# A change to a kernel

A Trainium2 kernel in raw Bass. Each change is traced through the code before it is run; then its result is given, and at the end why.

## The inputs

From the reference program:

~~~python
kernel_name = 'mk_cond_seq_d2_seqx_r8_58cd03'
~~~

The reference program's inputs, by name, type and shape:

~~~text
x: float32 [2, 512, 128]
cond_1024: float32 [2, 128]
L0_cond_ln1_g: float32 [128]
L0_cond_ln1_b: float32 [128]
L0_cond_ln2_g: float32 [128]
L0_cond_ln2_b: float32 [128]
L0_cond_ada_w: float32 [128, 768]
L0_cond_ada_b: float32 [768]
L0_cond_grid_wq: float32 [128, 128]
L0_cond_grid_wk: float32 [128, 128]
L0_cond_grid_wv: float32 [128, 128]
L0_cond_grid_wo: float32 [128, 128]
L0_cond_reg_wq: float32 [128, 128]
L0_cond_reg_wk: float32 [128, 128]
L0_cond_reg_wv: float32 [128, 128]
L0_cond_reg_wo: float32 [128, 128]
L0_cond_ent_wq: float32 [128, 128]
L0_cond_ent_wk: float32 [128, 128]
L0_cond_ent_wv: float32 [128, 128]
L0_cond_ent_wo: float32 [128, 128]
L0_cond_sem_wq: float32 [128, 128]
L0_cond_sem_wk: float32 [128, 128]
L0_cond_sem_wv: float32 [128, 128]
L0_cond_sem_wo: float32 [128, 128]
L0_cond_fus_wg: float32 [512, 4]
L0_cond_fus_bg: float32 [4]
L0_cond_fus_wo: float32 [128, 128]
L0_cond_ffn_w1: float32 [128, 512]
L0_cond_ffn_w2: float32 [512, 128]
L0_cond_ffn_w3: float32 [128, 512]
L1_cond_norm_g: float32 [128]
L1_cond_norm_b: float32 [128]
L1_cond_Wq: float32 [128, 128]
L1_cond_bq: float32 [128]
L1_cond_Wk: float32 [128, 128]
L1_cond_bk: float32 [128]
L1_cond_Wv: float32 [128, 128]
L1_cond_bv: float32 [128]
L1_cond_emb_W: float32 [128, 256]
L1_cond_emb_b: float32 [256]
L1_cond_sn_g: float32 [128]
L1_cond_sn_b: float32 [128]
L1_cond_out_W: float32 [128, 128]
L1_cond_out_b: float32 [128]
~~~

## The kernel

This version passes the check below. Parts that the changes do not touch are left out, as marked.

~~~python
from contextlib import ExitStack
import concourse.bass as bass
from concourse import mybir
F32 = mybir.dt.float32
BF16 = mybir.dt.bfloat16
ALU = mybir.AluOpType
ACT = mybir.ActivationFunctionType
AX = mybir.AxisListType
P = 128
B, S, D = 2, 512, 128
T = B * S
NT = T // P
QT = S // P
H, DH = 16, 8
G = 4
NG = H // G
F = 512
FT = F // P
# ... lines 19 to 41 stand in the diff
            return ctx.enter_context(nc.sbuf_tensor(name, shape, dt))
        def sem(name):
            return ctx.enter_context(nc.semaphore(name))
        qk_dram = [[nc.dram_tensor(f"qk_{t}{s}", [B * NG, G, DH, TERMS, S], BF16).ap() for s in "kq"] for t in "gs"]
        x_sb = sb("x_sb", [P, NT, D])
        pa = sb("pa", [P, A_END])
# ... lines 48 to 55 stand in the diff
        vb = sb("vb", [P, 4, QT, G, VW])
        prod = sb("prod", [P, 5 * NT * D])
        parts_mem = sb("parts", [P, 4, 3, B, S], BF16)
        kv = sb("kv", [P, 5, 2, NT, D])
        ql = sb("ql", [P, 2, NT, D])
        o_sb = sb("o_sb", [P, 2, QT, B * NG + 1, G * DH])
# ... lines 62 to 68 stand in the diff
        bst = sb("bst", [P, NT, 6])
        rstd = sb("rstd", [P, 4, NT])
# ... lines 71 to 77 left out
        ls = sb("ls", [P, 5 * NT * H])
        lsm = sb("lsm", [P, 2, NT * H])
        wop = sb("wop", [P, B, 4, D + 4])
        a_buf = parts_mem[:, :, :, :, :].rearrange("p a b c d -> p (a b c d)")[:, 0:8192].bitcast(F32) \
# ... lines 82 to 85 left out
        pv = prod[:, :].rearrange("p (n t d) -> p n t d", n=5, t=NT)
        o_loc = pv[:, 1:4:2]
        woT_sb = oev[:, :].rearrange("p (i c) -> p i c", i=4)
# ... lines 89 to 95 stand in the diff
        th = kvf[:, 4096:5120].rearrange("p (n s) -> p n s", n=2)
        hv = kvf[:, 5120:6144].rearrange("p (n s) -> p n s", n=2)
# ... lines 98 to 116 left out
        OUT_BANKS = ((0, 1, 7), (2, 3, 4), (0, 1, 6), (0, 1, 7))
        OW = D + 4
        LAST = ((0, 1, 7), (2, 3, 4))
        ps = ctx.enter_context(nc.psum_tensor("ps", [P, 8, 512], F32))
        def bank(i):
            return ps[:, i, :]
        names = """warm_in warmed x0_in x1_in pa_in wqk_in wb_in wo_in wc_in rw_in cst_in grid0_out sem0_out
# ... lines 124 to 129 left out
          var3 rstd3 xh3_ready xT3 nx3 qv_mm k_mm q_max qv_ready q_exp k_max k_exp kt_mm kt_sb ctx_mm ctx_sb qT qT_sb
          yl_mm var4 rstd4 xh4_ready xT4 h4 h4_tanh u4 z_mm o_ready gb_ready""".split()
# ... lines 132 to 138 stand in the diff
                count[0] += 1
                ins.then_inc(s, 1)
                eng.wait_ge(s, count[0])
# ... lines 142 to 145 left out
        def _(sp):
            xs = x.rearrange("b (t p) d -> b p t d", p=P)
            sp.dma_start(x_sb[:, 0:QT, :], xs[0]).then_inc(sm["x0_in"], 16)
            sp.dma_start(pa[:, :], pk_a).then_inc(sm["pa_in"], 16)
            sp.dma_start(x_sb[:, QT:NT, :], xs[1]).then_inc(sm["x1_in"], 16)
            sp.dma_start(wb[:, 0:512], pk_b[:, 0:512]).then_inc(sm["wqk_in"], 16)
# ... lines 152 to 159 stand in the diff
            def parts_out(i):
                b, n = i // 4, i % 4
                ty, side = n // 2, n % 2
                dst = qk_dram[ty][side].rearrange("(b g) h d j q -> b (g h d) j q", b=B)[b]
                runs = ((5, 1, 0), (3, 2, 0), (0, 3, 0)) if side else ((0, 3, 0), (3, 2, 1), (5, 1, 2))
                for k, (j0, c, first) in enumerate(runs):
                    sp.wait_ge(sm[f"part{k + 1}"], i + 1)
                    src = parts_mem[:, n, first:first + (c if side else 1), b, :]
                    sp.dma_start(dst[:, j0:j0 + c, :], src if side else src.broadcast_to([P, c, S])) \
# ... lines 169 to 183 stand in the diff
                    far = P - 1 - edge
                    end = (NT - 1) * (edge > 0)
                    for dst, src in ((kv[to:to + BULK, slot], kv[at:at + BULK, 1]),
                                     (kv[to + BULK:to + P - 1, slot], kv[at + BULK:at + P - 1, 1]),
                                     (kv[edge:edge + 1, slot, :, tile_to:tile_to + NT - 1],
                                      kv[far:far + 1, 1, :, tile_at:tile_at + NT - 1]),
                                     (kv[edge:edge + 1, slot, :, end], kv[edge:edge + 1, 1, :, end])):
# ... lines 191 to 197 stand in the diff
            sp.wait_ge(qk_out[1][0], OUTS)
            load(1, 0)
            for i in range(4, 8):
# ... lines 201 to 221 stand in the diff
                sp.dma_start(dst[:, pair], x_sb[:, 2 * pair:2 * pair + 2, :]).then_inc(sm["out_done"], 16)
            sp.wait_ge(sm["out_done"], 16 * (NT // 2))
        @block.gpsimd
        def _(gp):
            link = chainer(gp, sm["gp_chain"])
            link(gp.memset(mhalf[:, :], -0.5))
            def inv_std(k, eps, t0, t1, var, ready):
                gp.wait_ge(*var)
                link(gp.tensor_scalar(rstd[:, k, t0:t1], mv[:, k, t0:t1, 1], eps, None, ALU.add))
                gp.tensor_tensor(rstd[:, k, t0:t1], rstd[:, k, t0:t1], mhalf[:, t0:t1], ALU.pow).then_inc(ready, 1)
            for b in range(B):
                inv_std(0, 1e-6, QT * b, QT * (b + 1), (sm["var1"], b + 1), sm["rstd1"])
            gp.memset(vb[:, :, :, :, :], 1.0).then_inc(sm["ones_set"], 1)
            gp.wait_ge(sm["nx_ready"], 2)
# ... lines 236 to 249 stand in the diff
                ins = gp.tensor_tensor(pv[:, n], kv[:, n, 0], ql[:, 0 if n < 3 else 1], ALU.mult)
            link(ins)
            pg = prod[:, :].rearrange("p (g d) -> p g d", d=DH)
            link(gp.tensor_tensor(pg[:, :, 0:4], pg[:, :, 0:4], pg[:, :, 4:8], ALU.add))
            link(gp.tensor_tensor(pg[:, :, 0:2], pg[:, :, 0:2], pg[:, :, 2:4], ALU.add))
# ... lines 255 to 284 stand in the diff
            link(gp.tensor_tensor(cgb, cond, rw[:, R_OB:R_OB + P].unsqueeze(1).broadcast_to([P, B, D]), ALU.mult))
            for b in range(B):
                inv_std(1, 1e-6, QT * b, QT * (b + 1), (sm["var2"], b + 1), sm["rstd2"])
            for b in range(B):
                inv_std(2, 1e-5, QT * b, QT * (b + 1), (sm["var3"], b + 1), sm["rstd3"])
                t = slice(QT * b, QT * (b + 1))
                gp.wait_ge(sm["x2_done"], b + 1)
# ... lines 292 to 295 left out
        def max_evac(act, step, par):
            act.wait_ge(sm["mt_ready"], step + 1)
            act.activation(mrow[:, par, :], bank(7)[0:3 * G, 0:S // 2].bitcast(BF16), ACT.Copy).then_inc(sm["mt_evac"], 1)
        @block.scalar
        def _(act):
            link = chainer(act, sm["act_chain"])
            act.sem_inc(sm["st_free"], 2)
# ... lines 303 to 320 left out
            for t in range(NT):
                act.wait_ge(sm["tok_mm"], t + 1)
                bk = bank(2 + t % 4)
# ... lines 324 to 332 left out
            for j in range(NT, 3 * NT):
                act.wait_ge(sm["tok_mm"], j + 1)
                src = bank(2 + j % 4)
                if j < 2 * NT:
                    dst = kv[:, 1:4:2, :, j - NT, :]
                    act.activation(dst, src.rearrange("p (n a d) -> p n a d", n=2, a=2), ACT.Copy).then_inc(sm["tok_act"], 1)
# ... lines 339 to 341 left out
                if j == 15:
                    max_evac(act, 0, 0)
            def o_evac(n):
# ... lines 345 to 377 stand in the diff
                act.activation(nT[:, b, :], bank((5, 0)[b]), ACT.Identity, scale=ga[:, 1, b:b + 1],
# ... lines 379 to 393 left out
            def q_exp(b):
                act.wait_ge(sm["q_max"], b + 1)
                qb = q_sb[:, QT * b:QT * (b + 1), :]
                act.activation(qb, qb, ACT.Exp).then_inc(sm["q_exp"], 1)
# ... lines 398 to 444 left out
        def _(dve):
            link = chainer(dve, sm["dve_chain"])
# ... lines 447 to 461 left out
            dve.tensor_copy(silb[:, :, :], sil[:, 2, :].unsqueeze(2).broadcast_to([P, B, P])).then_inc(sm["silb_ready"], 1)
# ... lines 463 to 475 left out
            dve.tensor_tensor(ba[:, :, :], ba[:, :, :], ada[:, 3:6, :], ALU.add).then_inc(sm["ga_ready"], 1)
# ... lines 477 to 480 left out
            dve.tensor_scalar(gr[:, :, D:2 * D], gr[:, :, D:2 * D], 0.5, None, ALU.mult).then_inc(sm["gr_ready"], 1)
            for i in range(9):
                if i < 8:
# ... lines 484 to 487 left out
                    dve.scalar_tensor_tensor(resid[i % 3], bank(4 + n), SCALE if n % 2 else 1.0, parts_mem[:, n, 0, b, :],
                                             ALU.mult, ALU.subtract).then_inc(sm["resid1"], 1)
                if i >= 1:
                    b, n = (i - 1) // 4, (i - 1) % 4
                    dve.wait_ge(sm["resid1"], i)
# ... lines 493 to 519 stand in the diff
                dve.reciprocal(orec[:, :].unsqueeze(2), t7[:, :, DH:DH + 1]).then_inc(sm["o_rec"], 1)
# ... lines 521 to 527 stand in the diff
                i, n, bk = ((0, 3, 6), (3, 1, 7))[k // 3]
                src = bank(bk)[:, 0:n * (D + 4)].rearrange("p (i c) -> p i c", i=n)
# ... lines 530 to 538 left out
                if k == 5:
                    ins.then_inc(sm["fold_sb"], 1)
                    dve.wait_ge(sm["fold_sb"], 1)
# ... lines 542 to 576 stand in the diff
                dve.wait_ge(sm["p_mm"], 2 * (k + 1))
# ... lines 578 to 586 left out
            def x1_pair(k):
                g = gate[:, k]
                dve.wait_ge(sm["gate_exp"], k + 1)
# ... lines 590 to 592 left out
                for m in range(8):
# ... lines 594 to 597 left out
                    src = bank(OUT_BANKS[k][j])[:, OW * i:OW * i + D] if i < 3 else \
# ... lines 599 to 608 left out
            def xhat(k, b, src, var, inv, ready):
                dve.wait_ge(inv, b + 1)
                dve.wait_ge(var, b + 1)
                for t in range(QT):
                    normalise(k, QT * b + t, xh[:, QT * b + t, :], src[:, t, :]).then_inc(ready, 1)
# ... lines 614 to 619 left out
            def stats2(b):
                dve.wait_ge(sm["x1_step"], 16 * (b + 1))
# ... lines 622 to 634 stand in the diff
                dve.scalar_tensor_tensor(hv[:, n % 2], th[:, n % 2], 1.0, bank(2 + 2 * (n % 2)), ALU.add, ALU.mult) \
# ... lines 636 to 638 left out
                dve.tensor_tensor(u_sb[:, f, b, :], hv[:, n % 2], bank(3 + 2 * (n % 2)), ALU.mult).then_inc(sm["u_ready"], 1)
            def x2(b):
# ... lines 641 to 644 left out
                dve.tensor_tensor(tiles(b), tiles(b), hb, ALU.add).then_inc(sm["x2_done"], 1)
# ... lines 646 to 649 left out
            def k_max(b):
# ... lines 651 to 654 left out
                dve.tensor_tensor(k[:, 2:3], pa[:, C_BK:C_BK + 1], k[:, 1:2], ALU.subtract).then_inc(sm["k_max"], 1)
# ... lines 656 to 748 left out
        def _(pe):
            pe.sem_inc(sm["ot_ready"], 1)
            pe.sem_inc(sm["a_free"], 2)
# ... lines 752 to 778 left out
            def token_product(j, halves=(0, 1)):
                dst = bank(2 + j % 4)
# ... lines 781 to 791 left out
                side, c = (nxb, 512 * (1 + j // NT)) if j < 2 * NT else (nxs, 1280)
# ... lines 793 to 816 left out
            def fold():
                pe.wait_ge(sm["woT_sb"], 1)
                for i in range(4):
                    dst = bank(6 + i // 3)[:, (D + 4) * (i % 3):(D + 4) * (i % 3 + 1)]
                    pe.matmul(dst[:, 0:D], woT_sb[:, i, :], wc[:, W_FWO:W_FWO + D], start=True, stop=True)
# ... lines 822 to 849 stand in the diff
                    ins = pe.matmul(bank(6)[VW * h:VW * (h + 1), q], vb[:, u, kt, h, :],
                                    a_buf[:, kt % 2, h, q], start=kt == 0 and half == 0, stop=kt == QT - 1 and half == 1)
# ... lines 852 to 869 stand in the diff
            pe.wait_ge(sm["gr_ready"], 1)
# ... lines 871 to 877 stand in the diff
                    if step == 0 and r == 7:
# ... lines 879 to 889 stand in the diff
                    pe.wait_ge(sm["loc_out"], 1)
                    pe.wait_ge(sm["s_max"], 16 * STEPS)
                elif t == QT:
                    pe.wait_ge(sm["o_norm"], STEPS + 1)
                elif t not in (1, QT + 1):
                    pe.wait_ge(sm["oT_sb"], t - 1)
                def tile(ty):
                    first = b * NG + 1
                    return o_sb[:, ty, q, first:first + NG, :].rearrange("p g c -> p (g c)")
                srcs = [tile(0), o_loc[:, 0, t, :], o_loc[:, 1, t, :], tile(1)]
                for i, src in enumerate(srcs):
                    ins = pe.transpose(bank((t % 2, 5 + t % 2 * 2)[b])[:, P * i:P * (i + 1)], src, ident)
                ins.then_inc(sm["oT"], 1)
            def out_product(t):
                k, j = t // 2, t % 2
                pe.wait_ge(sm["oT_sb"], (QT, QT, NT, NT)[k])
                if k == 0:
                    pe.wait_ge(sm["o_norm"], STEPS)
                elif k >= 2:
                    pe.wait_ge(sm["x1_step"], 8 if k == 2 else 24)
                    pe.wait_ge(sm["o_evac"], STEPS + 1)
                for i in range(4):
                    bk, c = (OUT_BANKS[k][j], OW * i) if i < 3 else (OUT_BANKS[k][2], OW * j)
# ... lines 913 to 960 stand in the diff
                if n >= 2:
# ... lines 962 to 1017 left out
            def xT2(b):
                pe.wait_ge(sm["oT_sb"], NT)
# ... lines 1020 to 1022 left out
            def xT4(b):
# ... lines 1024 to 1030 stand in the diff
            pe.wait_ge(sm["x1_step"], 8)
            pe.wait_ge(sm["o_evac"], STEPS + 1)
# ... lines 1033 to 1037 left out
            pe.wait_ge(sm["oT_sb"], NT)
# ... lines 1039 to 1087 left out
def _constants():
    import numpy as np
# ... lines 1090 to 1097 stand in the diff
        kside[3 * t + 1] = -s * at
        kside[3 * t + 2] = s
# ... lines 1100 to 1115 stand in the diff
        if t % QT == 0:
# ... lines 1117 to 1124 stand in the diff
    from concourse.bass_utils import run_bass_kernel_spmd as run
# ... lines 1126 to 1132 stand in the diff
    cond = a["cond_1024"]
    cols = np.stack([l0["ln1_g"], l0["ln2_g"], l1["sn_g"], l0["ln1_b"], l0["ln2_b"], l1["sn_b"], l1["norm_g"], l1["norm_b"],
                     l1["bk"], cond[0], cond[1], block(ab, 1), block(ab, 4), block(eb, 0), block(ab, 0), block(ab, 3),
                     block(eb, 1)], 1)
    pk_a = np.concatenate([cols, block(aw, 1), block(aw, 4), block(ew, 0), block(aw, 0), block(aw, 3), block(ew, 1),
                           block(aw, 2), block(aw, 5), eye, hmask, lmask], 1)
    pk_b = np.concatenate([l0["grid_wk"], l0["grid_wq"], l0["sem_wk"], l0["sem_wq"],
# ... lines 1140 to 1142 left out
    w2 = l0["ffn_w2"].reshape(FT, P, D).transpose(1, 0, 2).reshape(P, FT * D)
    pk_c = np.concatenate([l0["grid_wo"], l0["reg_wo"], l0["ent_wo"], l0["sem_wo"], l0["fus_wo"], fwg,
# ... lines 1145 to 1151 stand in the diff
    args.append(nc.dram_tensor("out", (B, S, D), F32, kind="ExternalOutput").ap())
    program(nc, *args)
    r = run(nc, [arrays], core_ids=[0])
    return r.results[0]["out"]
~~~

## The check

Each version is built for the chip and then run in the instruction-level simulator with its race detector on. The run must end, and the outputs must be finite and agree with the reference within bounds. A version can fail by a data race, a semaphore race, a deadlock, NaN or inf, wrong values, a read of memory that it has not written, or a refusal by the build. The simulator fills memory that was never written with NaN and refuses most reads of bytes that still belong to an earlier tile. The race detector takes semaphore waits and drains, with what follows from them, as order. Queue order serves between TensorE's matmuls and transposes, except in the row-tile case below; on another engine it does not order a compute instruction's write after an earlier compute instruction's read, whatever the distance. It also counts as data races, when nothing orders them, two engines on one PSUM bank and 32-partition quadrant, reads included; two matmuls from different row tiles of one tiling mode into one bank and quadrant; and two Pool instructions in which different Q7 cores both read or both write the same 16 partitions, the cores being counted from each operand's start partition. A wait on an engine's compute instruction covers its earlier compute instructions. Most reads of SBUF or PSUM bytes last written under another tensor's name are refused, padding included.

## Change 1, to the kernel above

~~~diff
--- before.py
+++ after.py
@@ -19,23 +19,27 @@
 SCALE = 1.0 / DH ** 0.5
 TERMS = 6
 DATA = TERMS * DH
-MROW = 64
+HALF = P // 2
+BIAS = 3 * QT
+MROW = DATA + BIAS
+PARTS = 3
+CROWS = HALF - DATA
 OUTS = 16 * 2 * 3
-LOADS = 16 * (2 + 1)
-ROWS = MROW + 3 * G
+LOADS = 16 * 2 * 2
 STEPS = 2 * B * NG
 VW = 32
 WARM = 20
-LOOPED = STEPS // 4 - 1
 T_AT = (5, 7, 9, 11)
 O_AT = (6, 7)
 BULK = 112
+HEADS = (1, 0, 3, 2)
+LOC_SOFT = 3
 C_GAIN, C_BIAS, C_NG, C_NB, C_BK, C_COND, C_ADA, C_END = 0, 3, 6, 7, 8, 9, 11, 17
 A_W, A_GW, A_ID, A_HM, A_LM, A_END = (C_END + n for n in (0, 768, 1024, 1152, 1280, 1304))
 R_G, R_BQ, R_BV, R_OB, R_COND, R_FB, R_END = 0, 256, 384, 512, 640, 896, 900
 W_WO, W_FWO, W_FWG, W_W1, W_W3, W_W2, W_QV, W_K, W_OUT, W_END = (
     0, 512, 640, 656, 1168, 1680, 2192, 2448, 2576, 2704)
-def program(nc, x, pk_a, pk_b, pk_c, rows, cst_bf, stk_c, stk_o, out):
+def program(nc, x, pk_a, pk_b, pk_c, rows, cst_bf, stk_c, out):
     ctx = ExitStack()
     with ctx:
         def sb(name, shape, dt=F32):
@@ -48,8 +52,8 @@
         wb = sb("wb", [P, 1536])
         wc = sb("wc", [P, W_END])
         rw = sb("rw", [P, R_END])
-        cb = sb("cb", [P, 2 * P], BF16)
-        stk = sb("stk", [ROWS, 4, 2, G, S], BF16)
+        cb = sb("cb", [P, 6 * P], BF16)
+        stk = sb("stk", [P, 4, 2, G // 2, S], BF16)
         nxb = sb("nx", [P, B, S])
         nxs = sb("nxs", [P, B, S])
         vc = sb("vc", [P, 2, B * NG, QT, G * DH])
@@ -62,7 +66,7 @@
         oev = sb("oev", [P, S])
         mneg = sb("mneg", [P, 2, G * QT])
         mres = sb("mres", [P, 2, G * QT])
-        mprt = sb("mprt", [P, 2, QT, 3, G], BF16)
+        mprt = sb("mprt", [P, 2, QT, G, PARTS], BF16)
         mrow = sb("mrow", [G * 3, 2, S], BF16)
         orec = sb("orec", [P, QT * G])
         mv = sb("mv", [P, 4, NT, 2])
@@ -89,7 +93,11 @@
         ident = pa[:, A_ID:A_ID + P]
         hmask = pa[:, A_HM:A_HM + P]
         lmask = pa[:, A_LM:A_LM + 3 * NT]
-        ident_b, diag_b = cb[:, 0:P], cb[:, P:2 * P]
+        ident_b = cb[:, 0:P]
+        def ident_h(half, f):
+            return cb[HALF * half:HALF * (half + 1), P * (2 + f):P * (3 + f)]
+        def diag_h(half, f):
+            return cb[HALF * half:HALF * (half + 1), P * (4 + f):P * (5 + f)]
         oT_sb = kvf[:, 0:2048].rearrange("p (n i c) -> p n i c", n=QT, i=4)
         xh = kvf[:, 2048:3072].rearrange("p (t d) -> p t d", t=NT)
         nT = kvf[:, 3072:4096].rearrange("p (b s) -> p b s", b=B)
@@ -132,7 +140,7 @@
         sm = {n: sem(n) for n in names}
         load_done = [sem(f"load_done{u}") for u in range(4)]
         v_done = [sem(f"v_done{u}") for u in range(4)]
-        m_done = [sem(f"m_done{u}") for u in range(4)]
+        m_done = [[sem(f"m_done{u}_{p}") for p in range(2)] for u in range(4)]
         def chainer(eng, s):
             count = [0]
             def link(ins):
@@ -152,8 +160,8 @@
             sp.dma_start(rw[:, :], rows).then_inc(sm["rw_in"], 16)
             sp.dma_start(wb[:, 512:1536], pk_b[:, 512:1536]).then_inc(sm["wb_in"], 16)
             stk_r = stk[:, :, :, :, :].rearrange("r a b c d -> r (a b c d)")
-            sp.dma_start(stk_r[DATA:MROW, :], stk_c).then_inc(sm["cst_in"], 16)
-            sp.dma_start(stk_r[MROW:ROWS, :], stk_o).then_inc(sm["cst_in"], 16)
+            for half in range(2):
+                sp.dma_start(stk_r[HALF * half + DATA:HALF * (half + 1), :], stk_c).then_inc(sm["cst_in"], 16)
             sp.dma_start(cb[:, :], cst_bf).then_inc(sm["cst_in"], 16)
             sp.dma_start(wc[:, 0:W_W1], pk_c[:, 0:W_W1]).then_inc(sm["wo_in"], 16)
             sp.dma_start(wc[:, W_W1:W_END], pk_c[:, W_W1:W_END]).then_inc(sm["wc_in"], 16)
@@ -169,15 +177,17 @@
                         .then_inc(qk_out[ty][b], 16)
             def load(u, bg):
                 for side in range(2):
-                    src = qk_dram[u % 2][side].rearrange("n h d j q -> n (d j) h q")
-                    sp.dma_start(stk[0:DATA, u, side, :, :], src[bass.ds(bg, 1)].rearrange("o r h q -> (o r) h q")) \
-                        .then_inc(load_done[u], 16)
-                sp.dma_start(stk[MROW:ROWS, u, 1, :, :].rearrange("r h q -> r (h q)"), stk_o[:, G * S:2 * G * S]) \
-                    .then_inc(load_done[u], 16)
-            def max_rows(step, u):
+                    src = qk_dram[u % 2][side].rearrange("n (p s) d j q -> n s (d j) p q", s=2)
+                    for half in range(2):
+                        sp.dma_start(stk[HALF * half:HALF * half + DATA, u, side, :, :], src[bg, half]) \
+                            .then_inc(load_done[u], 16)
+            def max_rows(step):
+                u = step % 4
                 sp.wait_ge(sm["mt_evac"], step + 1)
-                sp.dma_start(stk[MROW:ROWS, u, 1, :, :],
-                             mrow[:, u % 2, :].unsqueeze(1).broadcast_to([3 * G, G, S])).then_inc(m_done[u], 16)
+                for h in HEADS:
+                    at = HALF * (h % 2) + MROW
+                    sp.dma_start(stk[at:at + PARTS, u, 1, h // 2, :],
+                                 mrow[PARTS * h:PARTS * (h + 1), u % 2, :]).then_inc(m_done[u][h // 2], 16)
             def neighbours():
                 sp.wait_ge(sm["tok_act"], 3 * NT)
                 for slot, to, at, edge, tile_to, tile_at in ((0, 1, 0, 0, 1, 0), (2, 0, 1, P - 1, 0, 1)):
@@ -191,7 +201,6 @@
                         sp.dma_start(dst, src).then_inc(sm["kv_moved"], 16)
             for i in range(3):
                 parts_out(i)
-            sp.wait_ge(sm["cst_in"], 48)
             sp.wait_ge(qk_out[0][0], OUTS)
             load(0, 0)
             parts_out(3)
@@ -201,21 +210,16 @@
                 parts_out(i)
             for u in range(2, 4):
                 load(u, 1)
-            max_rows(0, 0)
+            max_rows(0)
             neighbours()
             for ty in range(2):
                 sp.wait_ge(qk_out[ty][1], OUTS)
-            def steps(it, last):
-                for u in range(4):
-                    n = 4 * it + u
-                    if not (last and u == 3):
-                        max_rows(n + 1, (u + 1) % 4)
-                    if not last:
-                        sp.wait_ge(sm["a_free"], 2 + 4 * (n + 1))
-                        load(u, 2 * (it + 1) + u // 2)
-            with sp.Fori(0, LOOPED) as it:
-                steps(it, False)
-            steps(LOOPED, True)
+            for n in range(STEPS):
+                if n + 1 < STEPS:
+                    max_rows(n + 1)
+                if n + 4 < STEPS:
+                    sp.wait_ge(sm["a_free"], 2 + 4 * (n + 1))
+                    load(n % 4, (n + 4) // 2)
             for pair in range(NT // 2):
                 sp.wait_ge(sm["o_ready"], pair + 1)
                 dst = out.rearrange("b (n t p) d -> p (b n) t d", n=2, p=P)
@@ -236,14 +240,30 @@
             for par in range(2):
                 gp.tensor_copy(nxs[:, :, par::2], nxb[:, :, 1 - par::2]).then_inc(sm["nxs_ready"], 1)
             l5 = ls[:, :].rearrange("p (n c) -> p n c", n=5)
-            def spread_v(u, bg):
-                gp.tensor_copy(vb[:, u, :, :, 0:DH].rearrange("p k h (o c) -> p o k h c", o=1),
-                               vc[:, u % 2, bass.ds(bg, 1)].rearrange("p o k (h c) -> p o k h c", h=G)) \
-                    .then_inc(v_done[u], 1)
+            def spread_v(n):
+                u, bg = n % 4, n // 2
+                gp.tensor_copy(vb[:, u, :, :, 0:DH].rearrange("p k h c -> p k h c"),
+                               vc[:, u % 2, bg].rearrange("p k (h c) -> p k h c", h=G)).then_inc(v_done[u], 1)
+            def split(step):
+                par = step % 2
+                m = mneg[:, par, :].rearrange("p (q h) -> p q h", h=G)
+                r = mres[:, par, :].rearrange("p (q h) -> p q h", h=G)
+                gp.wait_ge(sm["s_max"], 16 * (step + 1))
+                if step >= 2:
+                    gp.wait_ge(sm["mt_ready"], step - 1)
+                gp.tensor_copy(mprt[:, par, :, :, 0], m).then_inc(sm["split_step"], 1)
+                gp.wait_ge(sm["split_step"], 3 * step + 1)
+                gp.tensor_tensor(r, m, mprt[:, par, :, :, 0], ALU.subtract).then_inc(sm["split_step"], 1)
+                gp.wait_ge(sm["split_step"], 3 * step + 2)
+                gp.tensor_copy(mprt[:, par, :, :, 1], r).then_inc(sm["split_step"], 1)
+                gp.wait_ge(sm["split_step"], 3 * step + 3)
+                gp.tensor_tensor(mprt[:, par, :, :, 2], r, mprt[:, par, :, :, 1], ALU.subtract).then_inc(sm["m_split"], 1)
             gp.wait_ge(sm["ones_set"], 1)
             gp.wait_ge(sm["tok_act"], 2 * NT)
-            for u in range(4):
-                spread_v(u, u // 2)
+            for n in range(4):
+                spread_v(n)
+            split(0)
+            split(1)
             gp.wait_ge(sm["tok_act"], 4 * NT)
             gp.wait_ge(sm["kv_moved"], 16 * 8)
             for n in range(5):
@@ -255,30 +275,43 @@
             link(gp.tensor_tensor(ls[:, :].unsqueeze(2), pg[:, :, 0:1], pg[:, :, 1:2], ALU.add))
             lr = ls[:, 0:3 * NT * H].rearrange("p (n h) -> p n h", h=H)
             gp.tensor_tensor(lr, lr, lmask.unsqueeze(2).broadcast_to([P, 3 * NT, H]), ALU.add).then_inc(sm["loc_scores"], 1)
-            with gp.Fori(0, LOOPED) as it:
-                for u in range(4):
-                    gp.wait_ge(sm["a_free"], 2 + 4 * (4 * it + u + 1))
-                    spread_v(u, 2 * (it + 1) + u // 2)
-            gp.wait_ge(sm["loc_max"], 1)
-            gp.tensor_tensor(l5[:, 0:3, :], l5[:, 0:3, :], lsm[:, 0:1, :].broadcast_to([P, 3, NT * H]), ALU.subtract)
-            gp.tensor_tensor(l5[:, 3:5, :], l5[:, 3:5, :], lsm[:, 1:2, :].broadcast_to([P, 2, NT * H]), ALU.subtract) \
-                .then_inc(sm["loc_soft"], 1)
-            gp.wait_ge(sm["loc_exp"], 1)
-            link(gp.tensor_tensor(lsm[:, :, :], l5[:, 0:4:3, :], l5[:, 1:5:3, :], ALU.add))
-            gp.tensor_tensor(lsm[:, 0, :], lsm[:, 0, :], l5[:, 2, :], ALU.add).then_inc(sm["loc_sum"], 1)
-            for n in range(5):
+            def local_weights(n):
                 w = ls[:, n * NT * H:(n + 1) * NT * H].unsqueeze(2).broadcast_to([P, NT * H, DH])
-                ins = gp.tensor_tensor(pv[:, n].rearrange("p t (h d) -> p (t h) d", d=DH),
-                                       kv[:, n, 1].rearrange("p t (h d) -> p (t h) d", d=DH), w, ALU.mult)
-            link(ins)
-            link(gp.tensor_tensor(pv[:, 0], pv[:, 0], pv[:, 1], ALU.add))
-            gp.tensor_tensor(o_loc[:, 0], pv[:, 0], pv[:, 2], ALU.add)
-            link(gp.tensor_tensor(o_loc[:, 1], pv[:, 3], pv[:, 4], ALU.add))
-            gp.wait_ge(sm["loc_inv"], 4)
-            for a in range(2):
-                o8 = o_loc[:, a].rearrange("p t (h d) -> p (t h) d", d=DH)
-                ins = gp.tensor_tensor(o8, o8, lsm[:, a, :].unsqueeze(2).broadcast_to([P, NT * H, DH]), ALU.mult)
-            ins.then_inc(sm["loc_out"], 1)
+                link(gp.tensor_tensor(pv[:, n].rearrange("p t (h d) -> p (t h) d", d=DH),
+                                      kv[:, n, 1].rearrange("p t (h d) -> p (t h) d", d=DH), w, ALU.mult))
+            def local_part(n):
+                if n == LOC_SOFT:
+                    gp.wait_ge(sm["loc_max"], 1)
+                    gp.tensor_tensor(l5[:, 0:3, :], l5[:, 0:3, :], lsm[:, 0:1, :].broadcast_to([P, 3, NT * H]), ALU.subtract)
+                    gp.tensor_tensor(l5[:, 3:5, :], l5[:, 3:5, :], lsm[:, 1:2, :].broadcast_to([P, 2, NT * H]),
+                                     ALU.subtract).then_inc(sm["loc_soft"], 1)
+                elif n == LOC_SOFT + 2:
+                    gp.wait_ge(sm["loc_exp"], 1)
+                    link(gp.tensor_tensor(lsm[:, :, :], l5[:, 0:4:3, :], l5[:, 1:5:3, :], ALU.add))
+                    gp.tensor_tensor(lsm[:, 0, :], lsm[:, 0, :], l5[:, 2, :], ALU.add).then_inc(sm["loc_sum"], 1)
+                    local_weights(0)
+                elif n == LOC_SOFT + 3:
+                    local_weights(1)
+                    local_weights(2)
+                elif n == LOC_SOFT + 4:
+                    local_weights(3)
+                    local_weights(4)
+                elif n == LOC_SOFT + 5:
+                    link(gp.tensor_tensor(pv[:, 0], pv[:, 0], pv[:, 1], ALU.add))
+                    gp.tensor_tensor(o_loc[:, 0], pv[:, 0], pv[:, 2], ALU.add)
+                    link(gp.tensor_tensor(o_loc[:, 1], pv[:, 3], pv[:, 4], ALU.add))
+                elif n == LOC_SOFT + 6:
+                    gp.wait_ge(sm["loc_inv"], 1)
+                    for a in range(2):
+                        o8 = o_loc[:, a].rearrange("p t (h d) -> p (t h) d", d=DH)
+                        ins = gp.tensor_tensor(o8, o8, lsm[:, a, :].unsqueeze(2).broadcast_to([P, NT * H, DH]), ALU.mult)
+                    ins.then_inc(sm["loc_out"], 1)
+            for n in range(STEPS - 2):
+                if n + 4 < STEPS:
+                    gp.wait_ge(sm["a_free"], 2 + 4 * (n + 1))
+                    spread_v(n + 4)
+                split(n + 2)
+                local_part(n)
             gp.wait_ge(sm["rw_in"], 16)
             cond = rw[:, R_COND:R_COND + 256].rearrange("p (b d) -> p b d", b=B)
             gp.tensor_scalar(cgh, cond, 0.5, None, ALU.mult)
@@ -345,33 +378,30 @@
                 act.wait_ge(sm["a_free"], 4 * n + 2)
                 act.wait_ge(sm["ot_ready"], n + 1)
                 act.activation(oev[:, :], bank(6), ACT.Copy).then_inc(sm["o_evac"], 1)
-            def steps(it, last):
-                for u in range(4):
-                    n = 4 * it + u
-                    for kt in range(QT):
-                        act.wait_ge(sm["a_free"], 4 * n + kt + 1)
-                        for p in range(2):
-                            act.wait_ge(sm["st_ready"], 8 * n + 2 * kt + p + 1)
-                            act.activation(a_buf[:, kt % 2, 2 * p:2 * p + 2, :], ps[:, 2 + 2 * p:4 + 2 * p, :], ACT.Exp) \
-                                .then_inc(sm["st_free"], 1)
-                            if kt == 0 and p == 1:
-                                o_evac(n)
-                            if kt == 2 and p == 1 and not (last and u == 3):
-                                max_evac(act, n + 1, (u + 1) % 2)
-                        if last and u == 0 and kt == 1:
-                            act.wait_ge(sm["loc_soft"], 1)
-                            act.activation(ls[:, :], ls[:, :], ACT.Exp).then_inc(sm["loc_exp"], 1)
-                        if last and u == 3 and kt == 2:
-                            gate_exp(0)
+            def step(n):
+                for kt in range(QT):
+                    act.wait_ge(sm["a_free"], 4 * n + kt + 1)
+                    for p in range(2):
+                        act.wait_ge(sm["st_ready"], 8 * n + 2 * kt + p + 1)
+                        act.activation(a_buf[:, kt % 2, 2 * p:2 * p + 2, :], ps[:, 2 + 2 * p:4 + 2 * p, :], ACT.Exp) \
+                            .then_inc(sm["st_free"], 1)
+                        if kt == 0 and p == 1:
+                            o_evac(n)
+                        if kt == 1 and p == 0 and n + 1 < STEPS:
+                            max_evac(act, n + 1, (n + 1) % 2)
+                    if n == LOC_SOFT + 1 and kt == 0:
+                        act.wait_ge(sm["loc_soft"], 1)
+                        act.activation(ls[:, :], ls[:, :], ACT.Exp).then_inc(sm["loc_exp"], 1)
+                    if n == STEPS - 1 and kt == 2:
+                        gate_exp(0)
             def gate_exp(k):
                 act.wait_ge(sm["logits"], k + 1)
                 act.activation(gate[:, k], gate[:, k], ACT.Exp).then_inc(sm["gate_exp"], 1)
             act.wait_ge(sm["grid1_out"], OUTS)
             act.wait_ge(sm["sem1_out"], OUTS)
             act.wait_ge(sm["primed"], 1)
-            with act.Fori(0, LOOPED) as it:
-                steps(it, False)
-            steps(LOOPED, True)
+            for n in range(STEPS):
+                step(n)
             o_evac(STEPS)
             def nx2(b):
                 act.wait_ge(sm["xT2"], b + 1)
@@ -493,27 +523,12 @@
                     dve.wait_ge(sm["part2"], i)
                     dve.tensor_tensor(parts_mem[:, n, 2, b, :], resid[(i - 1) % 3], parts_mem[:, n, 1, b, :], ALU.subtract) \
                         .then_inc(sm["part3"], 1)
-            def row_max(step, r, par):
+            def row_max(step, r):
+                if r == 0 and step >= 2:
+                    dve.wait_ge(sm["m_split"], step - 1)
                 dve.wait_ge(sm["s_ready"], 16 * step + r + 1)
-                dve.tensor_reduce(mneg[:, par, r:r + 1], bank(r % 2), AX.X, ALU.max, negate=True) \
+                dve.tensor_reduce(mneg[:, step % 2, r:r + 1], bank(r % 2), AX.X, ALU.max, negate=True) \
                     .then_inc(sm["s_max"], 1)
-            def split(step, par, k):
-                m = mneg[:, par, :].rearrange("p (h q) -> p q h", h=G)
-                r = mres[:, par, :].rearrange("p (h q) -> p q h", h=G)
-                if k == 0:
-                    dve.wait_ge(sm["s_max"], 16 * (step + 1))
-                else:
-                    dve.wait_ge(sm["split_step"], 4 * step + k)
-                if k == 0:
-                    dve.tensor_copy(mprt[:, par, :, 0, :], m).then_inc(sm["split_step"], 1)
-                elif k == 1:
-                    dve.tensor_tensor(r, m, mprt[:, par, :, 0, :], ALU.subtract).then_inc(sm["split_step"], 1)
-                elif k == 2:
-                    dve.tensor_copy(mprt[:, par, :, 1, :], r).then_inc(sm["split_step"], 1)
-                elif k == 3:
-                    dve.tensor_tensor(r, r, mprt[:, par, :, 1, :], ALU.subtract).then_inc(sm["split_step"], 1)
-                else:
-                    dve.tensor_copy(mprt[:, par, :, 2, :], r).then_inc(sm["m_split"], 1)
             def o_inv(n):
                 t7 = bank(7).rearrange("p (n c) -> p n c", c=VW)
                 dve.wait_ge(sm["ot_ready"], n + 2)
@@ -521,7 +536,7 @@
             def o_norm(n, ty, slot):
                 t4d = bank(7).rearrange("p (q h c) -> p q h c", q=QT, c=VW)
                 dve.wait_ge(sm["o_rec"], n + 1)
-                dst = o_sb[:, ty, :, bass.ds(slot, 1), :].rearrange("p q o (h d) -> p q (o h) d", d=DH)
+                dst = o_sb[:, ty, :, slot, :].rearrange("p q (h d) -> p q h d", d=DH)
                 inv = orec[:, :].rearrange("p (q h) -> p q h", q=QT).unsqueeze(3).broadcast_to([P, QT, G, DH])
                 dve.tensor_tensor(dst, t4d[:, :, :, 0:DH], inv, ALU.mult).then_inc(sm["o_norm"], 1)
             def fold(k):
@@ -542,35 +557,30 @@
                     dve.memset(bank(6), 1.0).then_inc(sm["primed"], 1)
             for step in range(2):
                 for r in range(4 * G):
-                    row_max(step, r, step)
-                    if step == 1 and r < 5:
-                        split(0, 0, r)
+                    row_max(step, r)
                     if step == 0 and 8 <= r < 14:
                         fold(r - 8)
-            def steps(it, last):
-                for u in range(4):
-                    n = 4 * it + u
-                    ahead = not (last and u >= 2)
-                    for kt in range(QT):
-                        for r in range(4 * kt, 4 * kt + 4):
-                            if ahead:
-                                row_max(n + 2, r, u % 2)
-                            if r < 5 and not (last and u == 3):
-                                split(n + 1, (u + 1) % 2, r)
-                            if r == 4:
-                                o_inv(n)
-                            if r == 5:
-                                o_norm(n, (u + 1) % 2, 2 * it + (u + 1) // 2)
-                            if last and u == 2 and r in T_AT:
-                                t = T_AT.index(r)
-                                dve.wait_ge(sm["oT"], t + 1)
-                                dve.tensor_copy(oT_sb[:, t], bank(t % 2).rearrange("p (i c) -> p i c", i=4)) \
-                                    .then_inc(sm["oT_sb"], 1)
-                            if last and (u, r) in ((0, 11), (0, 15), (1, 3), (1, 7)):
-                                c = NT * H // 4 * (2 * u + (r % 8 == 7 or r == 15))
-                                dve.wait_ge(sm["loc_sum"], 1)
-                                dve.reciprocal(lsm[:, :, c:c + NT * H // 4], lsm[:, :, c:c + NT * H // 4]) \
-                                    .then_inc(sm["loc_inv"], 1)
+            def step_max(n):
+                ahead = n + 2 < STEPS
+                for r in range(4 * G):
+                    if ahead:
+                        row_max(n + 2, r)
+                    if r == 8:
+                        o_inv(n)
+                    if r == 9:
+                        o_norm(n, (n + 1) % 2, (n + 1) // 2)
+                    if n == LOC_SOFT and r == 3:
+                        dve.wait_ge(sm["loc_scores"], 1)
+                        link(dve.tensor_tensor(lsm[:, :, :], l5[:, 0:4:3, :], l5[:, 1:5:3, :], ALU.max))
+                        dve.tensor_tensor(lsm[:, 0, :], lsm[:, 0, :], l5[:, 2, :], ALU.max).then_inc(sm["loc_max"], 1)
+                    if n == LOC_SOFT + 4 and r == 3:
+                        dve.wait_ge(sm["loc_sum"], 1)
+                        dve.reciprocal(lsm[:, :, :], lsm[:, :, :]).then_inc(sm["loc_inv"], 1)
+                    if n == STEPS - 2 and r in T_AT:
+                        t = T_AT.index(r)
+                        dve.wait_ge(sm["oT"], t + 1)
+                        dve.tensor_copy(oT_sb[:, t], bank(t % 2).rearrange("p (i c) -> p i c", i=4)) \
+                            .then_inc(sm["oT_sb"], 1)
             def gate_logits(k):
                 g, g3 = gate[:, k], gate_3[:, k]
                 b0, _, b3 = OUT_BANKS[k]
@@ -622,13 +632,9 @@
                 norm_stats(1, b, tiles(b), sm["var2"], done=2)
             def xh2(b):
                 xhat(1, b, tiles(b), sm["var2"], sm["rstd2"], sm["xh2_ready"])
-            with dve.Fori(0, LOOPED) as it:
-                steps(it, False)
             l5 = ls[:, :].rearrange("p (n c) -> p n c", n=5)
-            dve.wait_ge(sm["loc_scores"], 1)
-            link(dve.tensor_tensor(lsm[:, :, :], l5[:, 0:4:3, :], l5[:, 1:5:3, :], ALU.max))
-            dve.tensor_tensor(lsm[:, 0, :], lsm[:, 0, :], l5[:, 2, :], ALU.max).then_inc(sm["loc_max"], 1)
-            steps(LOOPED, True)
+            for n in range(STEPS):
+                step_max(n)
             def ffn(b, f):
                 n = FT * b + f
                 dve.wait_ge(sm["h_tanh"], n + 1)
@@ -822,28 +828,45 @@
                     ins = pe.matmul(dst[:, D:D + 4], woT_sb[:, i, :], wc[:, W_FWG + 4 * i:W_FWG + 4 * (i + 1)],
                                     start=True, stop=True)
                 ins.then_inc(sm["fold_mm"], 1)
-            def score(u, r, step):
-                h, q = r // QT, r % QT
+            def score(step, r):
+                u, half, q, pair = step % 4, r % 2, r // G, r % G // 2
+                at = HALF * half
                 dst = bank(r % 2)
-                if step is not None:
+                if 16 * step + r >= 2:
                     pe.wait_ge(sm["s_max"], 16 * step + r - 1)
-                ins = pe.matmul(dst, stk[:, u, 1, h, P * q:P * (q + 1)], stk[:, u, 0, h, :], start=True, stop=u % 2 == 1)
-                if u % 2 == 0:
-                    ins = pe.matmul(dst[:, P * q:P * (q + 1)], ident_b, diag_b, start=False, stop=True)
-                ins.then_inc(sm["s_ready"], 1)
-            def score_t(u, kt, h, step):
-                if h % 2 == 0:
-                    pe.wait_ge(sm["st_free"], 8 * step + 2 * kt + h // 2 + 1)
-                dst = bank(2 + h)
-                ins = pe.matmul(dst, stk[:, u, 0, h, P * kt:P * (kt + 1)], stk[:, u, 1, h, :], start=True, stop=u % 2 == 1)
-                if u % 2 == 0:
-                    ins = pe.matmul(dst[:, P * kt:P * (kt + 1)], ident_b, diag_b, start=False, stop=True)
-                if h % 2 == 1:
+                ins = pe.matmul(dst, stk[at:at + MROW, u, 1, pair, P * q:P * (q + 1)], stk[at:at + MROW, u, 0, pair, :],
+                                start=True, stop=u % 2 == 1)
+                if u % 2 == 1:
+                    ins.then_inc(sm["s_ready"], 1)
+            def score_diag(step, r, f):
+                half, q = r % 2, r // G
+                if step % 2 == 0:
+                    ins = pe.matmul(bank(r % 2)[:, P * q:P * (q + 1)], ident_h(half, f), diag_h(half, f),
+                                    start=False, stop=f == 1)
+                    if f == 1:
+                        ins.then_inc(sm["s_ready"], 1)
+            def score_t(step, kt, h):
+                u, half, pair = step % 4, h % 2, h // 2
+                at = HALF * half
+                if half == 1:
+                    pe.wait_ge(sm["st_free"], 8 * step + 2 * kt + pair + 1)
+                ins = pe.matmul(bank(2 + h), stk[at:at + MROW + PARTS, u, 0, pair, P * kt:P * (kt + 1)],
+                                stk[at:at + MROW + PARTS, u, 1, pair, :], start=True, stop=u % 2 == 1)
+                if u % 2 == 1 and half == 0:
                     ins.then_inc(sm["st_ready"], 1)
-            def weighted(u, kt, step, half):
+            def score_t_diag(step, kt, h, f):
+                half = h % 2
+                if step % 2 == 0:
+                    ins = pe.matmul(bank(2 + h)[:, P * kt:P * (kt + 1)], ident_h(half, f), diag_h(half, f),
+                                    start=False, stop=f == 1)
+                    if half == 0 and f == 1:
+                        ins.then_inc(sm["st_ready"], 1)
+            def weighted(step, kt, half):
+                u = step % 4
                 if half == 0:
                     pe.wait_ge(sm["st_free"], 2 + 8 * step + 2 * kt + 2)
                     if kt == 0:
+                        pe.wait_ge(v_done[u], step // 4 + 1)
                         pe.wait_ge(sm["o_evac"], step + 1)
                 q = slice(S // 2 * half, S // 2 * (half + 1))
                 for h in range(G):
@@ -852,18 +875,20 @@
                 if half == 1:
                     ins.then_inc(sm["a_free"], 1)
             def o_back(n):
-                pe.wait_ge(sm["mt_evac"], n + 1)
+                pe.wait_ge(sm["mt_evac"], min(n + 2, STEPS))
                 pe.wait_ge(sm["o_evac"], n + 1)
                 for q in range(QT):
                     ins = pe.transpose(bank(7)[:, P * q:P * (q + 1)], oev[:, P * q:P * (q + 1)], ident)
                 ins.then_inc(sm["ot_ready"], 1)
-            def max_t(step, par, normed):
+            def max_t(step):
                 pe.wait_ge(sm["m_split"], step + 1)
-                if normed is not None:
-                    pe.wait_ge(sm["o_norm"], normed)
+                if step >= 2:
+                    pe.wait_ge(sm["o_norm"], step - 1)
+                elif step == 1:
+                    pe.wait_ge(sm["mt_evac"], 1)
                 for q in range(QT):
-                    ins = pe.transpose(bank(7)[0:3 * G, P // 2 * q:P // 2 * (q + 1)].bitcast(BF16),
-                                       mprt[:, par, q].rearrange("p c h -> p (c h)"), ident_b)
+                    ins = pe.transpose(bank(7)[0:PARTS * G, HALF * q:HALF * (q + 1)].bitcast(BF16),
+                                       mprt[:, step % 2, q].rearrange("p h c -> p (h c)"), ident_b)
                 ins.then_inc(sm["mt_ready"], 1)
             pe.wait_ge(sm["cst_in"], 48)
             pe.wait_ge(sm["nxs_ready"], 2)
@@ -871,7 +896,9 @@
             for step in range(2):
                 pe.wait_ge(load_done[step], LOADS)
                 for r in range(4 * G):
-                    score(step, r, step if 16 * step + r >= 2 else None)
+                    score(step, r)
+                    for f in range(2):
+                        score_diag(step, r, f)
                     token_unit(16 * step + r)
                     if step == 0 and r == 3:
                         wo_transposes()
@@ -879,11 +906,14 @@
                         fold()
                     if step == 1 and r == 8:
                         pe.wait_ge(sm["fold_sb"], 1)
-                        max_t(0, 0, None)
-            pe.wait_ge(m_done[0], 16)
+                        max_t(0)
             pe.wait_ge(sm["tok_act"], 4 * NT)
-            for h in range(G):
-                score_t(0, 0, h, 0)
+            for h in HEADS:
+                if h % 2 == 1:
+                    pe.wait_ge(m_done[0][h // 2], 32)
+                score_t(0, 0, h)
+                for f in range(2):
+                    score_t_diag(0, 0, h, f)
             def out_t(t):
                 b, q = t // QT, t % QT
                 if t == 0:
@@ -913,48 +943,43 @@
                     ins = pe.matmul(bank(bk)[:, c:c + OW], oT_sb[:, t % QT, i, :], wop[:, t // QT, i, :],
                                     start=True, stop=True)
                 ins.then_inc(sm["p_mm"], 1)
-            def steps(it, last):
-                for u in range(4):
-                    n = 4 * it + u
-                    ahead = not (last and u >= 2)
-                    w = (u + 2) % 4
-                    for kt in range(QT):
-                        if kt == 0 and ahead:
-                            pe.wait_ge(load_done[w], LOADS * (it + 1 + (u >= 2)))
-                        more = not (last and u == 3 and kt == 3)
-                        if kt == 3 and more:
-                            pe.wait_ge(m_done[(u + 1) % 4], 16 * (it + 1 + (u == 3)))
-                        def st(h):
-                            if more and kt < 3:
-                                score_t(u, kt + 1, h, n)
-                            elif more:
-                                score_t((u + 1) % 4, 0, h, n + 1)
-                        def s(i):
-                            if ahead:
-                                score(w, 4 * kt + i, n + 2)
-                            elif u == 2 and 4 * kt + i in T_AT:
-                                out_t(T_AT.index(4 * kt + i))
-                            elif u == 3 and 4 * kt + i in O_AT:
-                                out_product(O_AT.index(4 * kt + i))
-                        s(0)
-                        st(0)
-                        st(1)
-                        s(1)
-                        if kt == 0:
-                            pe.wait_ge(v_done[u], it + 1)
-                        weighted(u, kt, n, 0)
-                        s(2)
-                        st(2)
-                        st(3)
-                        s(3)
-                        if kt == 1 and not (last and u == 3):
-                            max_t(n + 1, (u + 1) % 2, n + 1)
-                        weighted(u, kt, n, 1)
-                        if kt == 0:
-                            o_back(n)
-            with pe.Fori(0, LOOPED) as it:
-                steps(it, False)
-            steps(LOOPED, True)
+            def score_pair(n, kt, j):
+                s, t = (n + 2, 4 * kt + j), (n, kt + 1, HEADS[j])
+                if kt == QT - 1:
+                    t = (n + 1, 0, HEADS[j])
+                    if n + 1 < STEPS and j % 2 == 0:
+                        pe.wait_ge(m_done[(n + 1) % 4][j // 2], 32 * ((n + 1) // 4 + 1))
+                ahead, more = n + 2 < STEPS, t[0] < STEPS
+                if ahead:
+                    score(*s)
+                if more:
+                    score_t(*t)
+                for f in range(2):
+                    if ahead:
+                        score_diag(*s, f)
+                    if more:
+                        score_t_diag(*t, f)
+                r = 4 * kt + j
+                if n == STEPS - 2 and r in T_AT:
+                    out_t(T_AT.index(r))
+                elif n == STEPS - 1 and r in O_AT:
+                    out_product(O_AT.index(r))
+            def step(n):
+                for kt in range(QT):
+                    if kt == 0 and n + 2 < STEPS:
+                        pe.wait_ge(load_done[(n + 2) % 4], LOADS * ((n + 2) // 4 + 1))
+                    score_pair(n, kt, 0)
+                    score_pair(n, kt, 1)
+                    weighted(n, kt, 0)
+                    score_pair(n, kt, 2)
+                    score_pair(n, kt, 3)
+                    weighted(n, kt, 1)
+                    if kt == 0 and n + 1 < STEPS:
+                        max_t(n + 1)
+                    if kt == 1:
+                        o_back(n)
+            for n in range(STEPS):
+                step(n)
             def h_products(b, f):
                 n = FT * b + f
                 pe.wait_ge(sm["nx2"], b + 1)
@@ -1024,7 +1049,7 @@
                 transposes(LAST[b][0], xh, sm["xT4"], sm["xh4_ready"], QT * b)
             def keep_warm(bk, n):
                 for _ in range(n):
-                    pe.matmul(bank(bk)[:, 0:2 * P], ident_b, cb[:, :], start=True, stop=True)
+                    pe.matmul(bank(bk)[:, 0:2 * P], ident_b, cb[:, 0:2 * P], start=True, stop=True)
             pe.wait_ge(sm["wc_in"], 16)
             for t in range(2, QT):
                 out_product(t)
@@ -1090,8 +1115,8 @@
     bf = mybir.dt.np(BF16)
     tok = np.arange(S)
     tile, at = tok // P, tok % P
-    kside = np.zeros((MROW - DATA, S), np.float32)
-    qside = np.zeros((MROW - DATA, S), np.float32)
+    kside = np.zeros((BIAS, S), np.float32)
+    qside = np.zeros((BIAS, S), np.float32)
     for t in range(QT):
         s = np.sign(tile - t).astype(np.float32)
         kside[3 * t] = -s * P * (tile - t)
@@ -1100,16 +1125,16 @@
         qside[3 * t] = tile == t
         qside[3 * t + 1] = tile == t
         qside[3 * t + 2] = (tile == t) * at
-    stk_c = np.zeros((MROW - DATA, 4, 2, G, S), np.float32)
+    stk_c = np.zeros((CROWS, 4, 2, G // 2, S), np.float32)
     for u in (0, 2):
-        stk_c[:, u, 0] = kside[:, None, :]
-        stk_c[:, u, 1] = qside[:, None, :]
-    stk_o = np.zeros((3, G, 4, 2, G, S), np.float32)
-    for h in range(G):
-        stk_o[:, h, :, 0, h] = 1.0
+        stk_c[:BIAS, u, 0] = kside[:, None, :]
+        stk_c[:BIAS, u, 1] = qside[:, None, :]
+    stk_c[BIAS:BIAS + PARTS, :, 0] = 1.0
     i = np.arange(P)
     diag = -np.abs(i[:, None] - i[None, :]).astype(np.float32)
-    cst_bf = np.concatenate([np.eye(P, dtype=np.float32), diag], 1)
+    eye = np.eye(P, dtype=np.float32)
+    halves = [np.concatenate([m[HALF * f:HALF * (f + 1)]] * 2, 0) for m in (eye, diag) for f in range(2)]
+    cst_bf = np.concatenate([eye, diag] + halves, 1)
     hmask = (i[:, None] // DH == i[None, :] // DH).astype(np.float32)
     lmask = np.zeros((P, 3, NT), np.float32)
     for t in range(NT):
@@ -1117,8 +1142,7 @@
             lmask[0, 0, t] = -1e9
         if t % QT == QT - 1:
             lmask[P - 1, 2, t] = -1e9
-    return (np.eye(P, dtype=np.float32), hmask, lmask.reshape(P, 3 * NT), cst_bf.astype(bf),
-            stk_c.reshape(MROW - DATA, -1).astype(bf), stk_o.reshape(3 * G, -1).astype(bf))
+    return eye, hmask, lmask.reshape(P, 3 * NT), cst_bf.astype(bf), stk_c.reshape(CROWS, -1).astype(bf)
 def kernel(**inputs):
     import numpy as np
     import concourse.bacc as bacc
@@ -1126,7 +1150,7 @@
     a = {k: np.asarray(v) for k, v in inputs.items()}
     l0 = {k[8:]: v for k, v in a.items() if k.startswith("L0_cond_")}
     l1 = {k[8:]: v for k, v in a.items() if k.startswith("L1_cond_")}
-    eye, hmask, lmask, cst_bf, stk_c, stk_o = _constants()
+    eye, hmask, lmask, cst_bf, stk_c = _constants()
     def block(w, j):
         return w[..., P * j:P * (j + 1)]
     aw, ab, ew, eb = l0["ada_w"], l0["ada_b"], l1["emb_W"], l1["emb_b"]
@@ -1145,7 +1169,7 @@
                            l0["ffn_w1"], l0["ffn_w3"], w2, l1["Wq"], l1["Wv"], l1["Wk"], l1["out_W"]], 1)
     row = np.concatenate([block(ab, 2), block(ab, 5), l1["bq"], l1["bv"], l1["out_b"], cond[0], cond[1], l0["fus_bg"]])
     arrays = {"x": a["x"], "pk_a": pk_a, "pk_b": pk_b, "pk_c": pk_c, "rows": np.broadcast_to(row, (P, R_END)),
-              "cst_bf": cst_bf, "stk_c": stk_c, "stk_o": stk_o}
+              "cst_bf": cst_bf, "stk_c": stk_c}
     arrays = {k: np.ascontiguousarray(v) for k, v in arrays.items()}
     nc = bacc.Bacc("TRN2", target_bir_lowering=False, num_devices=1)
     args = [nc.dram_tensor(k, v.shape, mybir.dt.from_np(v.dtype), kind="ExternalInput").ap() for k, v in arrays.items()]
~~~

### Trace

1. Hunks in order.
- Constants: `HALF=64`, `BIAS=12`, `MROW=60`, `PARTS=3`, `CROWS=16`, `LOADS=64`, `HEADS`, `LOC_SOFT`; `LOOPED` and `stk_o` go.
- Buffers: `cb` is 6*P wide; `stk` is [P,4,2,2,S]; `mprt` is [P,2,QT,G,PARTS]; half views `ident_h`/`diag_h` appear; `m_done` becomes 4x2.
- SP: two `stk_c` DMAs, four per `load`, four per `max_rows`; an early `cst_in` wait goes; the loop is unrolled.
- Pool: `split` moves here from DVE; `spread_v` and the local attention spread over steps.
- ACT: `step(n)` unrolled, `max_evac` at kt 1, p 0, local exp at step 4.
- DVE: `step_max(n)`, `o_inv` at r=8, `o_norm` at r=9, local max at step 3, reciprocal at step 7.
- PE: half-array `score`/`score_t` in banks 0-5, diagonals in two parts, `max_t` at kt 0, `o_back` at kt 1, banks 6 and 7.
- Host: `stk_c` and `cst_bf` rebuilt. `keep_warm` is sliced to 2*P.

2. Constant layout. `stk_c` has 16 rows, landing at 48..63 and 112..127. Bias rows 0..11 give 48..59; rows 12..14, side 0, are ones at 60..62. `score` contracts 60 rows and omits the max rows; `score_t` contracts 63. For f=0,1, `ident_h` times `diag_h` sums eye rows 64f..64f+63 against diag rows, so both together give the full diagonal. Columns 2,3 are eye and 4,5 are diag, matching `P * (2 + f)` and `P * (4 + f)`. The values agree. `stk` takes 4*2*2*512*2 = 16384 bytes against 32768 before.

3. Does removing `sp.wait_ge(sm["cst_in"], 48)` expose a write? `load` touches rows 0..47 and 64..111, disjoint from the constant rows. `max_rows` does touch 60..62 and 124..126, but it follows `mt_evac`, which follows `mt_ready`, and PE waited `cst_in` 48 (three DMAs of 16) before any score. Ordered.

4. Head mapping. `(p s)` with s=2 puts head h in half h%2, pair h//2. `score` uses q=r//4, half r%2, pair r%4//2, so column r is q*4+h; `split` views `(q h)`. `mprt` transposes to rows 3h+c, and `max_rows` copies `mrow[PARTS * h:...]` for head h. Consistent.

5. DMA counts. A load gives 64, and PE waits `LOADS * ((n + 2) // 4 + 1)`: 64 at n=0, 128 at n=2, 256 at n=13. `max_rows` gives 32 per `m_done[u][pair]`; step 0 waits 32, step 4 waits 64, step 15 waits 128. Reload of slot n%4 waits `a_free` 2+4*(n+1), the end of step n's weighted products, which follow all of step n's `score` and `score_t`. Ordered.

6. Can two row tiles meet in one bank? `score` puts half r%2 in bank r%2; `score_t` puts half h%2 in bank 2+h. Of these products, banks 0,2,4 receive only row tile 0 and banks 1,3,5 only row tile 64. At j=0 the score is half 0 in bank 0 and the transposed score is head 1, half 1, in bank 3 or its successor pair's bank. The interleaved accumulation groups sit in separate banks, so one start flag cannot clear another's bits. `st_ready` comes on the second head (half 0) of a pair, and the check lets a wait on it cover the earlier head.

7. Pool `split`. `mneg` parity reuse: DVE waits `m_split >= step - 1` at r=0, so split(step-2) is finished. `mprt` reuse: Pool waits `mt_ready >= step - 1`. Inside, each operation after the first waits `split_step` 3*step+1, +2, +3. For step 2 these are 7, 8, 9, after six from steps 0 and 1. `mres` is reused after `mt_ready`, which itself followed `m_split`. Closed.

8. Local attention. Pool n=3 waits `loc_max` from DVE step 3, r=3; ACT step 4 waits `loc_soft`; Pool n=5 waits `loc_exp`; DVE step 7 waits `loc_sum`; Pool n=9 waits `loc_inv` 1. Pool n=5 first needs all of `s_max` for step 7, which DVE issues in step 5. No cycle. `loc_out` is needed by PE at n=14, later than its producer.

9. Bank 7 in a middle trip, n=6. `max_t(7)` waits `o_norm` 6, so `o_norm(5)` has finished reading. ACT evacuates it at kt 1, p 0, which needs `st_ready` 51, issued by PE in kt 0. `o_back(6)` waits `mt_evac` 8 and then raises `ot_ready` to 8. DVE at r=8 runs `o_inv(6)`, waiting `ot_ready` 8. PE has issued `o_back(6)` before score r=8, so DVE's place agrees with it.

10. Step 14. `T_AT` r=5 runs `out_t(0)`, which waits `loc_out` and `s_max` 256; both are met. The copies at r=5 and r=7 precede DVE's `o_inv(14)` at r=8, and PE issues `o_back(14)` after r=7. Later `out_t` calls wait `oT_sb`. After this step `o_norm` stands at 15, since `o_norm(0)` to `o_norm(14)` each add one.

11. Last trip, n=15: does the moved `o_back` still precede everything that needs it? `O_AT = (6, 7)` is unchanged. In `score_pair(15, 1, 2)`, r = 4*1+2 = 6, so `elif n == STEPS - 1 and r in O_AT` calls `out_product(0)`. There k=0 and the code does `pe.wait_ge(sm["o_norm"], STEPS)`, that is 16. The sixteenth increment is `o_norm(15)`, which waits `o_rec` 16 from `o_inv(15)`, and that waits `dve.wait_ge(sm["ot_ready"], n + 2)` = 17.

12. Value of `ot_ready` then: one from `pe.sem_inc(sm["ot_ready"], 1)` and fifteen from `o_back(0)` to `o_back(14)`, total 16. The seventeenth comes from `o_back(15)`, now under `if kt == 1: o_back(n)`, which stands after all four `score_pair` calls of kt 1. PE sits at the wait inside the third of those. In the old code `if kt == 0: o_back(n)` ran before r=6, so the same wait was satisfiable.

13. Could another engine supply the count? ACT's `o_evac(n)` waits `ot_ready` n+1 with one advance per step, which agrees with one increment per `o_back`. DVE is itself stopped at `o_inv(15)`, so nothing later in its stream can raise `o_norm`. The other wait in `out_product(0)`, `oT_sb` 4, is met by step 14. The cycle is PE on `o_norm` 16, DVE on `ot_ready` 17, PE's own later `o_back(15)`.

14. Even without the wait, `o_back(15)` would overwrite all 512 columns of bank 7, where `out_product(0)` and `(1)` place their fourth part (`OUT_BANKS[0][2]` = 7). That is secondary, since the machine never gets there.

15. Weighing. The half-array row tiles, the Pool split, the DMA counts and the local schedule close. The cycle of steps 11 to 13 is independent of timing and is met on every schedule in the last attention step. No earlier race was found in the printed lines. The forecast is a hang.

Verdict before the run: it deadlocks (chance of passing: 3 in 100).

### Result

The version deadlocked.

~~~text
DeadlockException: Deadlock detected!
simulate(): machine quiescent with 49 timeline(s) still parked — deadlock:
  core 0 I-1050: parked on SemWait { wait: SyncWait { sync_type: semaphore, id: 148, ant_name: Some("st_ready"), wait_mode: sem_ge_imm, wait_value: Some(126), wait_reg: None }, receive_overhead_ns: 8 }
  core 0 I-1837: parked on SemWait { wait: SyncWait { sync_type: semaphore, id: 152, ant_name: Some("ot_ready"), wait_mode: sem_ge_imm, wait_value: Some(17), wait_reg: None }, receive_overhead_ns: 7 }
[cut]
~~~

## Trying a fix

Steps 11 to 13 found it. `ot_ready` 17 is DVE's `o_inv(15)`; `st_ready` 126 is ACT at step 15, kt 2, p 1, whose diagonal follows the blocked `out_product(0)`. The moved `o_back` set this off; `O_AT` must move past kt 1, keeping the new placement.

~~~diff
--- before.py
+++ after.py
@@ -31,5 +31,5 @@
 WARM = 20
 T_AT = (5, 7, 9, 11)
-O_AT = (6, 7)
+O_AT = (8, 9)
 BULK = 112
 HEADS = (1, 0, 3, 2)
~~~

At r=8 PE has issued `o_back(15)`, so `ot_ready` reaches 17 and `o_norm` 16 before `out_product(0)` needs them; bank 7 is then read out. Both products still precede `weighted(15, 2, 0)`, so `gate_exp(0)` after kt 2 can get `logits`: its producer needs `p_mm` 2, and `st_free` 127 comes from kt 2, p 0, before that gate. The remaining risk is a fault in the tail that the hang hid; passing is likely. Chance of passing: 83 in 100.

The patched version failed with a data race.

~~~text
PsumBankConflict: PSUM bank conflict (core 0): PE WRITE(ps) and the earlier DVE READ(ps) both use PSUM bank 7, partitions 0-31, and nothing orders them: the earlier instruction is DVE instruction #348 and engine PE is only synchronized with DVE instructions through #346. Two engines may not access one 2048-byte PSUM bank within the same 32-partition quadrant at the same time, reads included and whether or not their bytes overlap (here partitions 0-127 on DVE and 0-127 on PE): the bank is one single-ported RAM per partition and the hardware does not arbitrate. On trn2 the NEFF runs to completion and NRT reports TRAINIUM_NC_ERROR_TYPE_PSUM_COLLISION (NRT_EXEC_COMPLETED_WITH_ERR, code 1004), a colliding read can return corrupted data and a colliding Activation or DVE write is mostly dropped; measured for every pairing of a PE write, an Activation read or write and a DVE read or write in one block, clean across quadrants and across banks. Order the two with a semaphore wait, or put them on different banks. (neuron-cc's scheduler fences such pairs, in a pass concourse does not run; Tile s
~~~

### A second try, on top of the first

The deadlock is gone; the first cause held, and a race now shows. The message names a PE write and DVE read #348 in bank 7, with PE synchronized only through #346. In DVE's step 14, the copy at r=7 raises `oT_sb` to 2, which `out_t(3)` waits for; `o_inv(14)` and `o_norm(14)` are the next two instructions. That fits #346, #347 and #348. PE's next write of bank 7 is `o_back(15)`. Its own waits name only ACT's `mt_evac` and `o_evac`. In earlier steps `max_t(n + 1)` now runs before `o_back(n)` and waits for `o_norm` n, but step 15 has no `max_t(16)`. The change's reordering thus left the last `o_back` uncovered. It needs `o_norm` 15, best waited for inside `o_back`.

~~~diff
--- before.py
+++ after.py
@@ -877,4 +877,6 @@
             def o_back(n):
                 pe.wait_ge(sm["mt_evac"], min(n + 2, STEPS))
+                if n + 1 >= STEPS:
+                    pe.wait_ge(sm["o_norm"], n)
                 pe.wait_ge(sm["o_evac"], n + 1)
                 for q in range(QT):
~~~

The wait orders `o_norm(14)`, and `o_inv(14)` before it, ahead of the write by `o_back(15)`. It can be met: `o_norm(14)` needs `ot_ready` 16 from `o_back(14)` and `oT` 2, both issued by PE in step 14. A later call with n=16 would wait for `o_norm` 16, which `out_product(0)` has already awaited. What remains is another hidden fault in the left-out tail, where bank 7 is used again; passing is likelier than not. Chance of passing: 82 in 100.

The patched version passed the check.

The run confirms both patches together, though not on a chip; neither was passed alone. The patched version cures both faults and adds no excess order: `o_back` gains its wait only where `n + 1 >= STEPS`, and for a call with n=16 `out_product(0)` has already awaited that count. It gives up starting the two products in kt 1. The first try's "whose diagonal follows" is false: step 15 is odd, so `score_t` itself raises `st_ready`, for head 2. Its forecast put the risk in the tail; the race lay at `o_back(15)`. The place where DVE computes the logits for `gate_exp(0)`, and any call of `o_back` after step 15, stand in left-out lines, so what the tries say of them rests on the passing run.

## Why change 1 failed

The code decides the hang: an engine cannot meet its own wait with a later instruction. Before the change, `if kt == 0: o_back(n)` stood ahead of r=6. A chip would hang too; the Trainium skill's page on debugging hangs lists unsatisfiable waits.

For the race, the check's rule asks for order between two engines on one PSUM bank and quadrant. Formerly `max_t(15)` waited `o_norm` 15 on PE itself, ahead of `o_back(15)`; now it waits 14.

The trace in hindsight. The forecast was right, and steps 11 to 13 decided it. Step 6 is false in "in bank 3 or its successor pair's bank": j=0 always takes head 1, bank 3. Step 10 is false in "Later `out_t` calls wait `oT_sb`": t=1 is excepted, and in step 14 only t=2 and t=3 wait. Step 9 tested the bank 7 order at n=6 only, so the trace missed that at n=15 no `max_t` is issued and the guard through `mt_evac` does not reach `o_norm(14)`. In the failing version the waits of `out_product(0)` stand before `o_back(15)` and cover that gap: `oT_sb` 4 and `o_norm` 16 both come after `o_norm(14)` on DVE. The second try's "The change's reordering thus left the last `o_back` uncovered" therefore holds only once the products have moved, as the first try's run shows. Step 14's overwrite is absent from the patched version, where the products follow `o_back(15)`.

To carry over. When a producer moves later in a pipelined step, recount, in every trip and above all in one with work of its own such as the last, each wait that now stands ahead of it on its engine and depends on it, directly or through another engine. Also recheck a guard borrowed from a neighbouring operation, both in the trip where that operation is skipped and when that operation is moved.
